# A change to a kernel

A Trainium2 kernel in Tile. Each change is traced through the code before it is run; then its result is given, and at the end why.

## The reference

~~~python
import numpy as np
import jax
import jax.numpy as jnp
def _softmax(x, axis=-1):
    return jax.nn.softmax(x, axis=axis)
def _gelu(x):
    return jax.nn.gelu(x, approximate=True)
def _silu(x):
    return jax.nn.silu(x)
def _sigmoid(x):
    return jax.nn.sigmoid(x)
def _layernorm(x, axis=-1, eps=1e-05):
    m = jnp.mean(x, axis=axis, keepdims=True)
    v = jnp.var(x, axis=axis, keepdims=True)
    return (x - m) / jnp.sqrt(v + eps)
def _scatter_add(tgt, idx, src, axis=0):
    return tgt.at[idx].add(src)
def _segment_sum(src, seg, n):
    return jax.ops.segment_sum(src, seg, n)
kernel_name = 'mk_gnn_resnorm_d1_gnn_r16_4ca5b6'
def setup_inputs(seed: int=0):
    np.random.seed(seed)
    _w = jnp.asarray
    def _rec_inputs():
        import jax
        import jax.numpy as jnp
        _gk = jax.random.key(seed)
        x = -0.0002221 + 1 * jax.random.normal(jax.random.fold_in(_gk, 1), (3125, 768), jnp.float32)
        _s = jax.random.randint(jax.random.fold_in(_gk, 2), (25000,), 0, 3125, jnp.int32)
        _d = jax.random.randint(jax.random.fold_in(_gk, 3), (25000,), 0, 3125, jnp.int32)
        _loop = jnp.arange(3125, dtype=jnp.int32)
        src = jnp.concatenate([_s, _d, _loop])
        dst = jnp.concatenate([_d, _s, _loop])
        _o = jnp.argsort(dst, stable=True)
        src = src[_o]
        dst = dst[_o]
        edge_type_3 = jax.random.randint(jax.random.fold_in(_gk, 12), (53125,), 0, 3, jnp.int32)
        return (x, src, dst, edge_type_3)
    x, src, dst, edge_type_3 = _rec_inputs()
    def _L0_gnn_setup():
        import jax, jax.numpy as jnp
        import numpy as np
        NEG_SLOPE = 0.2
        EPS = 1e-16
        N_NODES = 2048
        N_EDGES = 10000
        DIM = 768
        HEADS1 = 4
        OUT1 = DIM // HEADS1
        HEADS2 = 1
        OUT2 = DIM
        N_REL = 3
        def rgat_conv(x, W, q, k, b, src, dst, etype, heads, out_ch, n_nodes):
            xr = jnp.einsum('nd,rdf->rnf', x, W)
            oi = xr[etype, dst]
            oj = xr[etype, src]
            qi = oi @ q
            kj = oj @ k
            alpha = jax.nn.leaky_relu(qi + kj, NEG_SLOPE)
            m = jax.ops.segment_max(alpha, dst, num_segments=n_nodes)
            e = jnp.exp(alpha - m[dst])
            z = jax.ops.segment_sum(e, dst, num_segments=n_nodes)
            a = e / (z[dst] + EPS)
            msg = (a[:, :, None] * oj.reshape(-1, heads, out_ch)).reshape(-1, heads * out_ch)
            out = jax.ops.segment_sum(msg, dst, num_segments=n_nodes)
            return out + b
        key = jax.random.key(seed)
        ks = jax.random.split(key, 12)
        s = 0.02
        return {'x': jax.random.normal(ks[0], (N_NODES, DIM), dtype=jnp.float32), 'edge_index': jax.random.randint(ks[1], (2, N_EDGES), 0, N_NODES, dtype=jnp.int64), 'edge_type': jax.random.randint(ks[2], (N_EDGES,), 0, N_REL, dtype=jnp.int64), 'W1': jax.random.normal(ks[3], (N_REL, DIM, HEADS1 * OUT1), dtype=jnp.float32) * s, 'q1': jax.random.normal(ks[4], (HEADS1 * OUT1, HEADS1), dtype=jnp.float32) * s, 'k1': jax.random.normal(ks[5], (HEADS1 * OUT1, HEADS1), dtype=jnp.float32) * s, 'b1': jnp.zeros((HEADS1 * OUT1,), dtype=jnp.float32), 'W2': jax.random.normal(ks[6], (N_REL, DIM, HEADS2 * OUT2), dtype=jnp.float32) * s, 'q2': jax.random.normal(ks[7], (HEADS2 * OUT2, HEADS2), dtype=jnp.float32) * s, 'k2': jax.random.normal(ks[8], (HEADS2 * OUT2, HEADS2), dtype=jnp.float32) * s, 'b2': jnp.zeros((HEADS2 * OUT2,), dtype=jnp.float32)}
    _L0_gnn_all = _L0_gnn_setup()
    _L0_gnn_in = {k: v for k, v in _L0_gnn_all.items() if k in ('W1', 'q1', 'k1', 'b1', 'W2', 'q2', 'k2', 'b2')}
    del _L0_gnn_all
    return {'x': x, 'src': src, 'dst': dst, 'edge_type_3': edge_type_3, 'L0_gnn_W1': _L0_gnn_in['W1'], 'L0_gnn_q1': _L0_gnn_in['q1'], 'L0_gnn_k1': _L0_gnn_in['k1'], 'L0_gnn_b1': _L0_gnn_in['b1'], 'L0_gnn_W2': _L0_gnn_in['W2'], 'L0_gnn_q2': _L0_gnn_in['q2'], 'L0_gnn_k2': _L0_gnn_in['k2'], 'L0_gnn_b2': _L0_gnn_in['b2']}
def reference(x, src, dst, edge_type_3, L0_gnn_W1, L0_gnn_q1, L0_gnn_k1, L0_gnn_b1, L0_gnn_W2, L0_gnn_q2, L0_gnn_k2, L0_gnn_b2):
    import jax
    import jax.numpy as jnp
    def _L0_gnn_ref(x, edge_index, edge_type, W1, q1, k1, b1, W2, q2, k2, b2):
        import jax, jax.numpy as jnp
        import numpy as np
        NEG_SLOPE = 0.2
        EPS = 1e-16
        N_NODES = 2048
        N_EDGES = 10000
        DIM = 768
        HEADS1 = 4
        OUT1 = DIM // HEADS1
        HEADS2 = 1
        OUT2 = DIM
        N_REL = 3
        def rgat_conv(x, W, q, k, b, src, dst, etype, heads, out_ch, n_nodes):
            xr = jnp.einsum('nd,rdf->rnf', x, W)
            oi = xr[etype, dst]
            oj = xr[etype, src]
            qi = oi @ q
            kj = oj @ k
            alpha = jax.nn.leaky_relu(qi + kj, NEG_SLOPE)
            m = jax.ops.segment_max(alpha, dst, num_segments=n_nodes)
            e = jnp.exp(alpha - m[dst])
            z = jax.ops.segment_sum(e, dst, num_segments=n_nodes)
            a = e / (z[dst] + EPS)
            msg = (a[:, :, None] * oj.reshape(-1, heads, out_ch)).reshape(-1, heads * out_ch)
            out = jax.ops.segment_sum(msg, dst, num_segments=n_nodes)
            return out + b
        src, dst = (edge_index[0], edge_index[1])
        n = x.shape[0]
        h = rgat_conv(x, W1, q1, k1, b1, src, dst, edge_type, HEADS1, OUT1, n)
        h = jax.nn.elu(h)
        out = rgat_conv(h, W2, q2, k2, b2, src, dst, edge_type, HEADS2, OUT2, n)
        return out
    edge_index = jnp.stack([src, dst])
    x = _layernorm(x + _L0_gnn_ref(x, edge_index, edge_type_3, L0_gnn_W1, L0_gnn_q1, L0_gnn_k1, L0_gnn_b1, L0_gnn_W2, L0_gnn_q2, L0_gnn_k2, L0_gnn_b2), axis=-1)
    return x
_drawn_inputs = setup_inputs
def setup_inputs(seed=0):
    import zlib
    import numpy as np
    out = dict(_drawn_inputs(seed))
    spreads = {'L0_gnn_b1': (0.0, 0.1), 'L0_gnn_b2': (0.0, 0.1)}
    factors = {'L0_gnn_W1': 2.93, 'L0_gnn_q1': 8.0, 'L0_gnn_k1': 8.0, 'L0_gnn_q2': 8.0, 'L0_gnn_k2': 8.0}
    for name, (base, spread) in spreads.items():
        noise = np.random.default_rng([zlib.crc32(name.encode()), seed]).standard_normal(out[name].shape)
        drawn = base * np.exp(spread * noise) if base else spread * noise
        out[name] = jnp.asarray(drawn.astype(out[name].dtype))
    for name, factor in factors.items():
        out[name] = (out[name] * factor).astype(out[name].dtype)
    return out
~~~

## The kernel

This version passes the check below. Parts that the changes do not touch are left out, as marked.

~~~python
from contextlib import ExitStack
import concourse.bass as bass
import concourse.tile as tile
from concourse import mybir
from concourse._compat import with_exitstack
from concourse.masks import make_identity
F32 = mybir.dt.float32
F32R = mybir.dt.float32r
F16 = mybir.dt.float16
BF = mybir.dt.bfloat16
I32 = mybir.dt.int32
AF = mybir.ActivationFunctionType
# ... lines 13 to 17 left out
P = 128
# ... lines 19 to 21 left out
BIG = float(2**100)
# ... lines 23 to 28 left out
SLL = 9
# ... lines 30 to 43 left out
):
    nc = tc.nc
    N, D = x.shape
    R = layers[0]["W"].shape[0]
    E = src.shape[0]
    NB = (N + P - 1) // P
    NP = NB * P
    DT = D // P
    HALF = D // 2
    l1, l2 = layers
    H1 = l1["H"]
    F1 = D // H1
    EP = 125
    ET = E // EP
    assert EP * ET == E and D % P == 0 and H1 == 4 and l2["H"] == 1 and R == 3
    RW = D + 4
    HW = RW // 2
    CW = F1 + 1
    LL = FRONT + E + BACK
    NK = (NB - 1) * SL + SLL
    V, S, G, T = nc.vector, nc.scalar, nc.gpsimd, nc.tensor
    OOB = float(1 << 20)
    dram = ctx.enter_context(tc.tile_pool(name="fdram", bufs=1, space=DRAM))
    keep = ctx.enter_context(tc.tile_pool(name="keep", bufs=1))
# ... lines 68 to 70 left out
    tab1 = dram.tile([NP * R, RW], F32, name="ftab1")
    tab2 = dram.tile([NP * R, RW], F32, name="ftab2")
    kt1 = dram.tile([NP * R, 4], F32, name="kt1")
    xb_d = dram.tile([NP, D], F32, name="xb_d")
    w2_d = dram.tile([R * DT * P, 2 * D], F32, name="w2_d")
    ident = keep.tile([P, P], F32, name="fident")
    make_identity(nc, ident)
    row = keep.tile([P, P], F32, name="frow")
    G.iota(row, pattern=[[1, P]], base=0, channel_multiplier=0, allow_small_or_imprecise_dtypes=True)
    col = keep.tile([P, 1], F32, name="fcol")
    G.iota(col, pattern=[[0, 1]], base=0, channel_multiplier=1, allow_small_or_imprecise_dtypes=True)
    rel3 = keep.tile([P, R, 3], F32, name="rel3")
    for r in range(R):
        V.memset(rel3[:, r, :], float(r))
# ... lines 85 to 90 left out
    pall = keep.tile([P, NB, SL, H1], F32, name="pall")
    q1s = keep.tile([P, NB, H1, R, 3], BF, name="q1s")
    q2s = keep.tile([P, NB, R, 3], BF, name="q2s")
    wkq2 = keep.tile([P, R * DT, 2], F32, name="wkq2")
# ... lines 95 to 102 left out
    class Buffers:
        def __init__(self):
            w = [("W", i) for i in range(R * DT)]
# ... lines 106 to 108 left out
        def __getitem__(self, key):
            t = share[self.at[key]]
            return t if key[0] == "row" else t[:, :D]
        def want(self, *key):
            self.waiting.insert(0, key)
            self.go()
        def free(self, *key):
            self.spare.append(self.at.pop(key))
            self.go()
        def go(self):
            while self.waiting and self.spare:
                key = self.waiting.pop(0)
                self.at[key] = self.spare.pop(0)
# ... lines 122 to 129 left out
    def prepare(work, bank, wide, half):
        def tile_(dt):
            return work.tile([EP, ET], dt, name="e", bufs=6)
        di, si, ti = tile_(I32), tile_(I32), tile_(I32)
        for t, a in ((di, dst), (si, src), (ti, etype)):
            nc.scalar.dma_start(t, a.rearrange("(p t) -> p t", p=EP))
        cnt = work.tile([EP, 32], F32, name="cnt")
        V.memset(cnt, 0.0)
        pad = work.tile([P, 4, BACK // P], F32, name="pad")
        padb = work.tile([P, BACK // P], BF, name="padb")
        front = work.tile([P, 4, FRONT // P], F32, name="front")
        V.memset(pad[:, 0:3], 8192.0 * BIG)
        V.memset(pad[:, 3], -BIG)
        V.memset(front, -BIG)
# ... lines 144 to 149 stand in the diff
        dB = tile_(F32)
        V.tensor_scalar(dB, di, BIG, None, op0=ALU.mult)
        store(ed_d[1], dB)
        for a, lo_, n in ((front, 0, FRONT), (pad, FRONT + E, BACK)):
            G.dma_start(ed_d[:, lo_:lo_ + n].rearrange("r (p k) -> p r k", p=P), a)
            G.dma_start(dr_d[0, lo_:lo_ + n].rearrange("(p k) -> p k", p=P), padb[:, :n // P])
        blk = tile_(I32)
        V.tensor_single_scalar(blk, di, 7, op=ALU.logical_shift_right)
# ... lines 158 to 164 stand in the diff
                c = ed_d[1:2, FRONT:FRONT + 1]
                G.dma_start(win, bass.AP(tensor=c.tensor, offset=c.offset, ap=[[ET, EP], [1, ET + P]]))
                rx = tile_(F32)
                V.scalar_tensor_tensor(rx, si, float(R), ti, op0=ALU.mult, op1=ALU.add)
                store(ed_d[0], rx)
                yield
                tf = tile_(F32)
                V.tensor_copy(tf, ti)
                store(ed_d[2], tf)
                yield
                V.tensor_single_scalar(di, di, P - 1, op=ALU.bitwise_and)
# ... lines 176 to 178 left out
        junk = tile_(F32)
        V.tensor_tensor(junk, dB, win[:, 1:ET + 1], op=ALU.is_gt)
        V.tensor_reduce(cnt[:, 30:31], junk, AX.X, ALU.add)
        yield
        V.tensor_tensor(junk, dB, win[:, P:ET + P], op=ALU.is_equal)
        V.tensor_reduce(cnt[:, 31:32], junk, AX.X, ALU.add)
        yield
        df = tile_(F32)
        V.tensor_sub(df, dB, win[:, 1:ET + 1])
        store(ed_d[3], df)
        yield
        yield
# ... lines 191 to 197 stand in the diff
        V.tensor_sub(big[:, :NB], cf[:, 1:NB + 1], cf[:, 0:NB])
        V.tensor_scalar(big[:, :NB - 1], big[:, :NB - 1], float(CAP), None, op0=ALU.is_gt)
        V.tensor_scalar(big[:, NB - 1:NB], big[:, NB - 1:NB], float(SLL * P), None, op0=ALU.is_gt)
        V.tensor_copy(big[:, 30:32], cf[:, 30:32])
        V.memset(big[:, NB:30], 0.0)
        tot = work.tile([1, 1], F32, name="tot")
        V.tensor_reduce(tot, big, AX.X, ALU.add)
        V.tensor_copy(flag, tot)
        yield
    def transposes(psum, blocks):
        pts = []
        for i in range(DT // 2):
            pt = psum.tile([P, 2, 2 * P], F32, name=f"pt{i}", bufs=2)
            for f in range(2):
                for c, a in enumerate(blocks):
                    T.transpose(pt[:, f, c * P:(c + 1) * P], a[:, (2 * i + f) * P:(2 * i + f + 1) * P], ident)
            pts.append(pt)
        return pts
    def split_parts(work, pts, w, name="t"):
        parts = []
        for i, pt in enumerate(pts):
            H, L = (work.tile([P, 2, w if name != "t" else 2 * P], F32R, name=f"{name}{s}{i}",
                              bufs=2 if name == "t" else 1) for s in "HL")
            S.copy(H[:, :, :w], pt[:, :, :w])
# ... lines 222 to 224 left out
    def times(to, a, parts):
        w = to.shape[-1]
        n = 0
        for i, hl in enumerate(parts):
            for t in hl:
                for f in range(2):
                    T.matmul(to, a[:, 2 * i + f, :], t[:, f, :w], start=(n == 0), stop=(n == 2 * DT - 1))
                    n += 1
    def weights_kq(buf, work, psum, bank, wk, kqs, wH, wL, nodes, more):
        kqr = work.tile([P, DT, 2, H1], F32, name="kqr", bufs=1)
        for s, name in ((0, "k"), (1, "q")):
            nc.sync.dma_start(kqr[:, :, s, :], l1[name].rearrange("(t p) h -> p t h", p=P))
        V.memset(kqs.bitcast(F32), 0.0)
        kq = kqr.rearrange("p t s h -> p t (s h)")
        V.tensor_copy(kqs[:, :, 0:8], kq)
        V.tensor_sub(kqs[:, :, 8:16], kq, kqs[:, :, 0:8].bitcast(F32))
        V.memset(wk.bitcast(F32), 0.0)
        buf.go()
        more(1)
        def turn(m):
            raw = [buf["W", 2 * m + c] for c in range(2)]
            pts = transposes(psum, raw)
# ... lines 247 to 253 stand in the diff
            r, t = divmod(2 * m, DT)
            pk = bank[:, :2 * P]
            times(pk, kqs, parts)
            sm = work.tile([P, 2 * P], F32, name="sm", bufs=2)
            S.copy(sm[:16], pk[:16, :2 * P])
            return r, t, sm
        def place(r, t, sm):
# ... lines 261 to 270 stand in the diff
        got = {}
        prod = {}
        for m in range(M + 2):
            if m < M:
                got[m] = turn(m)
            nodes(m - M)
            if 0 <= m - 1 < M:
# ... lines 278 to 284 stand in the diff
            return (2 * m - 1, min(2, NB + 1 - 2 * m)) if m else (0, 1)
        def turn(m):
            b, nb = chunk(m)
            pts = transposes(psum, [buf["x", b + c] for c in range(nb)])
            for c in range(nb):
                buf.free("x", b + c)
            if m > 1:
                place(m - 2, prod.pop(m - 2))
            return split_parts(work, pts, nb * P, "t" if m else "t0")
        def product(m, parts):
# ... lines 295 to 298 left out
            S.copy(sm[:48, :w], pk[:48])
            return sm
        def place(m, sm):
            b, nb = chunk(m)
            pb = bank[:, 2 * P:]
            if m >= NCH - 2:
                pb = psum.tile([P, 2, 2 * P], F32, name="pt0", bufs=2)[:, 0, :]
            for c in range(nb):
                T.transpose(pb[:, c * 48:(c + 1) * 48], sm[:48, c * P:(c + 1) * P], ident[:48, :48])
            g = work.tile([P, 2, 48], F32, name="g48", bufs=2)
            S.copy(g[:, :nb], pb[:, :48 * nb].rearrange("p (c k) -> p c k", c=nb))
            kk = pre.tile([P, 2, R, H1], F32, name="kk", bufs=2)
            g4 = g.rearrange("p c (s r a h) -> p c s r a h", s=2, r=R, a=2)
            for c in range(nb):
                V.tensor_add(kk[:, c], g4[:, c, 0, :, 0, :], g4[:, c, 1, :, 0, :])
            (G if m < NCH - 4 else nc.sync).dma_start(
                kt1[b * P * R:(b + nb) * P * R, :].rearrange("(c p r) h -> p c r h", c=nb, r=R), kk[:, :nb])
# ... lines 316 to 369 stand in the diff
    def gather_rows(to, tab, b, j):
        i = ridx[:, b]
        if b in first_rows:
            i = rfirst[:, first_rows[b]]
        G.indirect_dma_start(out=to, out_offset=None, in_=tab, in_offset=_index(i[:, j:j + 1]),
                             bounds_check=NP * R - 1, oob_is_err=False)
    def start(b, into):
        if b not in into:
            into[b] = nc.sync.value_load(starts[0:1, b:b + 1], min_val=0, max_val=E)
        return into[b]
# ... lines 380 to 384 left out
    def a_load(pre, b):
        s = a_st[b] = {}
        r0 = start(b, regs)
        s["T"] = pre.tile([3 * SL, P], F32, name="T", bufs=2)
        nc.sync.dma_start(s["T"], at(ed_d, 0, 0, [[LL, 3], [P, SL], [1, P]], r0))
# ... lines 390 to 394 left out
    def x_load(pre, b):
        n = min(P, N - b * P)
        xs[b] = pre.tile([P, D], F32, name="xr", bufs=1)
        if n < P:
            V.memset(xs[b], 0.0)
        nc.sync.dma_start(xs[b][:n], x[b * P:b * P + n, :])
    def second_weights(r, wH, wL):
        i = slice(r * DT, (r + 1) * DT)
        w = w2_d[r * DT * P:(r + 1) * DT * P, :].rearrange("(i p) (s c f) -> p s i c f", p=P, s=2, c=2)
        for c in range(2):
            for s, o in ((0, wH), (1, wL)):
                nc.scalar.dma_start(o.bitcast(F32)[:, i, c * HW:c * HW + HALF], w[:, s, :, c])
                yield
        V.tensor_copy(wH[:, i, HALF:HW], wkq2[:, i])
        V.tensor_sub(wL[:, i, HALF:HW], wkq2[:, i], wH[:, i, HALF:HW].bitcast(F32))
    def phase1(pre, work, psum, wH, wL, qq):
        kts = [work.tile([P, SL, H1], F32, name=f"kt{i}", bufs=1) for i in range(3)]
        als = [work.tile([P, SL + 2, H1], F32, name=f"al{i}", bufs=1) for i in range(2)]
        for t in als:
            V.memset(t, 0.0)
        rows = share[:3]
        for t in rows:
            V.memset(t.rearrange("p (h f) -> p h f", h=H1)[:, :, F1:CW], 1.0)
        st = a_st
        def a_window(b):
            s = st[b]
            s["f"] = work.tile([H1 * SL, 3 * P + 1], F32, name="w", bufs=2)
            nc.sync.dma_start(s["f"], at(ed_d, 3, -P - 1, [[P, SL], [0, H1], [1, 3 * P + 1]], start(b, regs)))
        def a_index(b):
            s = st[b]
            pT = s["pi"] = psum.tile([P, 512], F32, name="pT", bufs=1)
            T.transpose(pT[:, :3 * SL], s["T"], ident[:3 * SL, :3 * SL])
        def a_index2(b):
            pT = st[b]["pi"]
            V.tensor_scalar(dl[:, b, :], pT[:, SL:2 * SL], 1.0 / BIG, -float(P * b), op0=ALU.mult, op1=ALU.add)
            inv = work.tile([P, SL], F32, name="inv", bufs=2)
            V.tensor_scalar(inv, dl[:, b, :], float(P), OOB, op0=ALU.is_ge, op1=ALU.mult)
# ... lines 432 to 444 left out
        def a_q2(b):
            s = st[b]
            pq = psum.tile([P, 2, 512], F32, name="pq", bufs=1)
            nq = H1 * R * 3
            hs = SL // 2
            for j in range(SL):
                T.matmul(pq[:, j // hs, (j % hs) * nq:(j % hs + 1) * nq], s["sT"][:, j * P:(j + 1) * P],
                         q1s[:, b].rearrange("p h r s -> p (h r s)"), start=True, stop=True)
            s["pq"] = pq
        def a_q3(b):
            s = st[b]
            pq = s["pq"]
            nq = H1 * R * 3
            hs = SL // 2
            tq = work.tile([P, SL, H1, R * 3], F32, name="tq", bufs=1)
            for c in range(2):
                V.tensor_tensor(tq[:, c * hs:(c + 1) * hs],
                                pq[:, c, :hs * nq].rearrange("p (j h k) -> p j h k", j=hs, h=H1),
                                s["oh"][:, c * hs:(c + 1) * hs, None, :].to_broadcast([P, hs, H1, R * 3]), op=ALU.mult)
            s["qe"] = work.tile([P, SL, H1], F32, name="qe", bufs=2)
            V.tensor_reduce(s["qe"], tq, AX.X, ALU.add)
        def a_alpha(b):
            s = st[b]
            a = work.tile([P, SL, H1], F32, name="a", bufs=2)
            V.tensor_add(a, s["qe"], kts[b % 3])
            s["al"] = als[b % 2]
            V.scalar_tensor_tensor(s["al"][:, 1:SL + 1, :], a, NEG_SLOPE, a, op0=ALU.mult, op1=ALU.max)
        def a_max(b):
            s = st[b]
            pa = psum.tile([P, 512], F32, name="pa", bufs=1)
            for c in range(3):
                T.transpose(pa[:H1 * SL, c * P:(c + 1) * P],
                            s["al"].rearrange("p j h -> p (j h)")[:, c * H1:(c + SL) * H1], ident)
            s["pa"] = pa
        def a_scan(b):
            s = st[b]
            pa, f = s["pa"], s["f"]
            F, B = (share[i][:H1 * SL, b % 2 * HW:b % 2 * HW + n] for i, n in ((7, 3 * P), (8, 2 * P)))
            V.tensor_tensor_scan(F, f[:, 0:3 * P], pa[:H1 * SL, :3 * P], -3e38, op0=ALU.add, op1=ALU.max)
            V.tensor_tensor_scan(B[:, ::-1], f[:, P + 1:3 * P + 1][:, ::-1], F[:, P:3 * P][:, ::-1], -3e38,
                                 op0=ALU.add, op1=ALU.max)
            s["e"] = work.tile([H1 * SL, P], F32, name="e", bufs=2)
            V.tensor_sub(s["e"], pa[:H1 * SL, P:2 * P], B[:, :P])
            S.activation(s["e"], s["e"], AF.Exp)
        def a_back(b):
            s = st[b]
            pT = s["pT"] = psum.tile([P, 512], F32, name="pT", bufs=1)
            T.transpose(pT[:, :H1 * SL], s["e"], ident[:H1 * SL, :H1 * SL])
        def a_put(b):
            pT = st.pop(b)["pT"]
            V.tensor_copy(pall[:, b].rearrange("p j h -> p (j h)"), pT[:, :H1 * SL])
        xt = {}
        b2r = share[5][:, :D]
        nc.sync.dma_start(b2r, l2["b"][None, :].to_broadcast([P, D]))
        spare = {NB - 2: dict(name="kq2", bufs=1), NB - 1: dict(name="w2hl", bufs=1)}
        def d_turn(b):
            xr = xs.pop(b)
            xt[b] = work.tile([P, 2, DT, P], F32R, **spare.get(b, dict(name="xT", bufs=2)))
            pt = psum.tile([P, 2, 512], F32, name="px", bufs=1)
            for t in range(DT):
                T.transpose(pt[:, t // 3, (t % 3) * P:(t % 3 + 1) * P], xr[:, t * P:(t + 1) * P], ident)
            p3 = pt[:, :, :3 * P]
            st["x", b] = xr, p3
        def d_split(b):
            xr, p3 = st.pop(("x", b))
            xT = xt[b].rearrange("p s (c t) n -> p s c (t n)", c=2)
            S.copy(xT[:, 0], p3)
            V.tensor_sub(xT[:, 1], p3, xT[:, 0].bitcast(F32))
            xb = share[4][:, :D]
            V.tensor_add(xb, xr, b2r)
            nc.sync.dma_start(xb_d[b * P:(b + 1) * P, :], xb)
        def d_group(b, r, c):
            po = psum.tile([P, 512], F32, name="po", bufs=2)
            xT = xt[b]
            n = 0
            for t in range(DT):
                i = r * DT + t
                sl = slice(c * HALF, (c + 1) * HALF)
                for s, w in ((0, wH), (0, wL), (1, wH)):
                    T.matmul(po[:, :HALF], xT[:, s, t, :], w[:, i, sl], start=(n == 0), stop=(n == 3 * DT - 1))
                    n += 1
            st["po", b, r, c] = po
        n_rows = []
        def d_row(b, r, c):
            po = st.pop(("po", b, r, c))
# ... lines 530 to 532 left out
            to = o.rearrange("p (h f) -> p h f", h=H1)[:, 2 * c:2 * c + 2, :F1]
            S.copy(to, po[:, :HALF].rearrange("p (h f) -> p h f", h=2))
            if c == 1:
                nc.sync.dma_start(
                    tab1[b * P * R:(b + 1) * P * R, :].rearrange("(p r) f -> p r f", r=R)[:, r, :], o)
        w2 = {}
        kq2 = work.tile([P, 2, D], F32, name="kq2", bufs=1)
        def w_load(i):
# ... lines 541 to 543 left out
            r, t = divmod(i, DT)
            w2[i] = share[3][:, :D]
            nc.sync.dma_start(w2[i], l2["W"][r, t * P:(t + 1) * P, :])
        def w_split(i):
            w = w2.pop(i)
            hl = work.tile([P, 2, D], F32R, name="w2hl", bufs=1)
            S.copy(hl[:, 0, :], w)
            V.tensor_sub(hl[:, 1, :], w, hl[:, 0, :].bitcast(F32))
            for s in range(2):
                j = work.tile([P, D], BF, name="w2j", bufs=1)
                V.scalar_tensor_tensor(j, w, 1.0, kq2[:, s, :], op0=ALU.mult, op1=ALU.mult,
                                       accum_out=wkq2[:, i, s:s + 1])
            nc.sync.dma_start(w2_d[i * P:(i + 1) * P, :].rearrange("p (s f) -> p s f", s=2), hl.bitcast(F32))
        def slots(b):
            return SLL if b == NB - 1 else SL
        a_index(0)
        a_index2(0)
        for j in range(SL):
# ... lines 562 to 570 stand in the diff
            for j in range(slots(b)):
                a_gather(b, j)
        def a_loads(b):
            a_load(pre, b)
        def a_loads2(b):
            a_load2(work, b)
# ... lines 577 to 583 stand in the diff
                 (2, a_window), (3, a_q3), (4, a_alpha), (5, a_max), (6, a_scan), (7, a_back), (8, a_put))
        last = ((-14, a_loads), (-9, a_loads2), (-9, a_index), (-8, a_index2), (-8, a_gathers), (-4, a_q), (-3, a_q2),
                (-3, a_window), (-2, a_q3), (-1, a_alpha), (0, a_max), (1, a_scan), (2, a_back), (3, a_put))
        for b in [*reversed(range(NB - 1)), NB - 1]:
            for d, f in steps if b < NB - 1 else last:
# ... lines 589 to 607 stand in the diff
                if m < 5:
                    x_load(pre, GB + 2 + m // 2)
            if m in (9, 17):
                w2s = second_weights(m // 16, wH, wL)
            if 9 <= m < 25:
                next(w2s, None)
            if 2 <= b < 2 + R * DT:
                if i == 0:
                    w_load(b - 2)
                if i == 2:
                    w_split(b - 2)
            if n < len(groups):
                d_group(*groups[n])
            if 0 < n <= len(groups):
                d_row(*groups[n - 1])
    def phase2(work, psum, wH, wL):
        bias1 = work.tile([P, D], F32, name="fbias1", bufs=1)
        nc.sync.dma_start(bias1, l1["b"][None, :].to_broadcast([P, D]))
        last_w2 = second_weights(R - 1, wH, wL)
        gs = share
# ... lines 628 to 636 left out
        def slot(k):
            if k < SLL:
                return NB - 1, k
            return divmod(k - SLL, SL)
        def gather(k):
            b, j = slot(k)
            gather_rows(gs[k % NG], tab1, b, j)
        def whole(k):
            return k < 8 and k % 2 == 1
        def high(k):
            b, j = slot(k)
            g = gs[k % NG]
            if whole(k):
                sel = work.tile([P, H1, P], F32, name="L", bufs=3)
                for h in range(H1):
                    V.tensor_scalar(sel[:, h], row, dl[:, b, j:j + 1], pall[:, b, j, h:h + 1],
                                    op0=ALU.is_equal, op1=ALU.mult)
# ... lines 654 to 656 left out
            for h in range(H1):
                c = slice(h * CW, (h + 1) * CW)
                S.activation(H[:, c], g[:, c], AF.Copy, scale=pall[:, b, j, h:h + 1])
            sel = work.tile([P, P], F32R, name="sel", bufs=4)
            (V if k % 3 == 0 else G).tensor_scalar(sel, row, dl[:, b, j:j + 1], None, op0=ALU.is_equal)
            st[k] = [sel, H]
        def low(k):
# ... lines 664 to 669 left out
            for h in range(H1):
                c = slice(h * CW, (h + 1) * CW)
                V.scalar_tensor_tensor(L[:, c], g[:, c], pall[:, b, j, h:h + 1], H[:, c].bitcast(F32),
                                       op0=ALU.mult, op1=ALU.subtract)
            st[k].append(L)
        def sums(k):
# ... lines 676 to 679 left out
            if whole(k):
                sel = st.pop(k)
                for h in range(H1):
                    c = slice(h % 2 * CW, (h % 2 + 1) * CW)
                    T.matmul(acc[:, h // 2, c], sel[:, h], gs[k % NG][:, h * CW:(h + 1) * CW], start=False,
                             stop=(k in ends2), skip_group_check=True)
                return
            sel, H, L = st.pop(k)
            for i, a in enumerate((H, L)):
                for c in range(2):
                    T.matmul(acc[:, c, :HW], sel, a[:, c * HW:(c + 1) * HW], start=(j == 0 and i == 0),
                             stop=(k in ends2 and i == 1), skip_group_check=True)
        def e_y(b):
# ... lines 693 to 695 left out
            V.tensor_scalar(rz, acc[:, :, :, F1], EPS, None, op0=ALU.add)
            V.reciprocal(rz, rz)
            y = s["y"] = work.tile([P, D], F32, name="y", bufs=1)
            for h in range(H1):
                f = slice(h * F1, (h + 1) * F1)
                V.scalar_tensor_tensor(y[:, f], acc[:, h // 2, h % 2, :F1], rz[:, h // 2, h % 2:h % 2 + 1],
                                       bias1[:, f], op0=ALU.mult, op1=ALU.add)
        def e_x(b):
            s = blk[b]
            s["ey"] = work.tile([P, D], F32, name="ey", bufs=1)
            S.activation(s["ey"], s["y"], AF.Exp)
# ... lines 707 to 710 left out
        def e_t(b):
            s = blk[b]
            pt = psum.tile([P, 2, 512], F32, name="pt", bufs=1)
            s["hT"] = work.tile([P, 2, DT, P], F32R, name="hT", bufs=2)
            for t in range(DT):
                T.transpose(pt[:, t // 3, (t % 3) * P:(t % 3 + 1) * P], s["ey"][:, t * P:(t + 1) * P], ident)
            s["pt"] = pt
        def e_s(b):
# ... lines 719 to 721 left out
            S.copy(hT[:, 0], p3)
# ... lines 723 to 727 left out
        def d_part(b, r, c, i):
            s = blk[b]
            if i == 0:
                s["po", r, c] = psum.tile([P, 512], F32, name="po", bufs=2)
            po, hT = s["po", r, c], s["hT"]
            wd = HW if c == 0 else HALF
            sl = slice(c * HW, c * HW + wd)
            for t in (2 * i, 2 * i + 1):
                for n, (k, w) in enumerate(((0, wH), (0, wL), (1, wH))):
                    T.matmul(po[:, :wd], hT[:, k, t, :], w[:, r * DT + t, sl], start=(t == 0 and n == 0),
                             stop=(t == DT - 1 and n == 2))
        def d_row(b, r, c):
            s = blk[b]
            wd = HW if c == 0 else HALF
            po = s["po", r, c]
            o = s["o"] = rows[(b * R + r) % 3] if c == 0 else s["o"]
            S.copy(o[:, c * HW:c * HW + wd], po[:, :wd])
            if c == 0:
                if r == 0:
                    s["q"] = work.tile([P, R], F32, name="q2", bufs=2)
                V.tensor_copy(s["q"][:, r:r + 1], po[:, HALF + 1:HW])
# ... lines 749 to 753 left out
        ev = {}
        def when(k, f, *a):
            ev.setdefault(k, []).append((f, a))
        LAG = 8
        first = SLL + LAG - 1
        for d, f in ((0, e_h), (1, e_t), (1, e_s), (1, e_s2)):
            when(first + d, f, order[0])
        for i, b in enumerate(order):
# ... lines 762 to 766 left out
            for m in range(SL):
                rc = divmod(m // 3, 2)
                k = e + m if i else first + 2 + m * (SL + 5) // SL
# ... lines 770 to 773 left out
        for k in range(max(ev) + 1):
# ... lines 775 to 780 left out
            if k == first:
# ... lines 782 to 787 left out
            for f, a in ev.get(k, []):
# ... lines 789 to 792 left out
    def x_load3(b):
        nc.sync.dma_start(xbs[b % len(xbs)], xb_d[b * P:(b + 1) * P, :])
    def phase3(work, psum):
# ... lines 796 to 800 left out
        gs = [work.tile([P, PART, RW], F32, name=f"G{i}", bufs=1) for i in range(NT)]
# ... lines 802 to 809 left out
        V.tensor_copy(rowp, row)
        def gather(k):
            b, j = divmod(k, SL)
# ... lines 813 to 820 left out
        def a_spread(b, i):
# ... lines 822 to 826 left out
            T.matmul(bc[:, :n], one, s["d"][:, 4 * i * P:4 * i * P + n], start=True, stop=True)
# ... lines 828 to 838 left out
        def a_q2(b):
# ... lines 840 to 842 left out
            for j in range(SL):
                T.matmul(pq[:, j * nq:(j + 1) * nq], s["sT"][:, j * P:(j + 1) * P],
# ... lines 845 to 851 left out
        def a_alpha(b):
            s = blk[b]
            a = work.tile([P, SL], F32, name="a", bufs=2)
            for i in range(PS):
                k = b * PS + i
                V.tensor_add(a[:, i * PART:(i + 1) * PART], s["qe"][:, i * PART:(i + 1) * PART], gs[k % NT][:, :, HALF])
            al = als[b % 2]
            V.scalar_tensor_tensor(al[:, 1:SL + 1], a, NEG_SLOPE, a, op0=ALU.mult, op1=ALU.max)
        def a_turn(b):
            pa = blk[b]["pa"] = psum.tile([P, 512], F32, name="pa", bufs=1)
            for c in range(3):
                T.transpose(pa[:SL, c * P:(c + 1) * P], als[b % 2][:, c:c + SL], ident)
# ... lines 864 to 873 left out
        def a_exp(b):
            e = blk[b]["e"]
            S.activation(e, e, AF.Exp)
        def a_back(b):
            s = blk[b]
            T.transpose(s["pa"][:, 3 * P:3 * P + SL], s["e"], ident[:SL, :SL])
# ... lines 880 to 887 left out
        def high(k):
            b, j = divmod(k, SL)
            g = gs[k // PART % NT][:, k % PART, :]
            p = blk[b]["p"][:, j:j + 1]
            if whole(k):
                sel = work.tile([P, P], F32, name="selp", bufs=4)
                V.tensor_scalar(sel, rowp, dl[:, b, j:j + 1], p, op0=ALU.is_equal, op1=ALU.mult)
# ... lines 895 to 897 left out
            S.activation(H, g, AF.Copy, scale=p)
            sel = work.tile([P, P], F32R, name="sel", bufs=4)
            if late(k):
                G.tensor_scalar(sel, row, dl[:, b, j:j + 1], None, op0=ALU.is_equal)
# ... lines 902 to 904 left out
        def low(k):
            if whole(k):
                return
            b, j = divmod(k, SL)
            g = gs[k // PART % NT][:, k % PART, :]
            L = work.tile([P, RW], F32R, name="L", bufs=3)
            V.scalar_tensor_tensor(L, g, blk[b]["p"][:, j:j + 1], st[k][1].bitcast(F32), op0=ALU.mult, op1=ALU.subtract)
            st[k].append(L)
        def sums(k):
            b, j = divmod(k, SL)
            sel, *parts = st.pop(k)
# ... lines 916 to 918 left out
            for i, a in enumerate(parts):
                for c in range(2):
                    T.matmul(acc[:, c, :HW], sel, a[:, c * HW:(c + 1) * HW], start=(j == 0 and i == 0),
                             stop=(k in ends and i == len(parts) - 1))
        def e_y(b):
# ... lines 924 to 930 left out
            V.scalar_tensor_tensor(yc, acc[:, :, :HALF], rz, yc, op0=ALU.mult, op1=ALU.add)
        def e_n(b):
# ... lines 933 to 935 left out
            for c in range(2):
                V.bn_stats(stats[:, c, :], y[:, c * HALF:(c + 1) * HALF])
# ... lines 938 to 941 left out
        def e_sd(b):
            sd = blk[b]["sd"]
            S.activation(sd, sd, AF.Sqrt)
        def e_low(b):
# ... lines 946 to 949 left out
            V.scalar_tensor_tensor(s["low"], s["mv"][:, 0:1], -1.0, sd, op0=ALU.mult, op1=ALU.mult)
        def e_out(b):
# ... lines 952 to 954 left out
            S.activation(y, y, AF.Identity, bias=s["low"], scale=s["sd"])
            nc.sync.dma_start(out[b * P:b * P + n, :], y[:n])
        ev = {}
        def when(k, f, *a):
            ev.setdefault(k, []).append((f, a))
        LAG = SL + 11
# ... lines 961 to 974 left out
        for k in range(max(ev) + 1):
# ... lines 976 to 979 left out
            for f, a in ev.get(k, []):
# ... lines 981 to 985 left out
    with tc.manual_schedule():
        with tc.tile_pool(name="share", bufs=1) as pool:
            share = [pool.tile([P, RW], F32, name=f"share{i}") for i in range(9)]
            two = pall.rearrange("p b j h -> p (b j h)")
            xbs = [t[:, :D] for t in share] + [two[:, i * D:(i + 1) * D] for i in range(2)]
            with tc.tile_pool(name="wbuf", bufs=1) as wbuf:
                wH = wbuf.tile([P, R * DT, D + 2], F32R, name="wH")
                wL = wbuf.tile([P, R * DT, D + 2], F32R, name="wL")
                with tc.tile_pool(name="pre", bufs=1) as pre:
                    qq = pre.tile([P, NB, H1, R], F32, name="qq")
                    with tc.tile_pool(name="work0", bufs=1) as work, tc.tile_pool(
                        name="psum0", bufs=1, space=PSUM
                    ) as psum:
                        bank = psum.tile([P, 512], F32, name="bank")
                        bits = prepare(work, bank, share[8], share[6].bitcast(BF))
                        def more(n):
                            for _ in range(n):
                                next(bits, None)
                        buf = Buffers()
                        more(1)
                        wk, kqs = (work.tile([P, DT, P], F32R, name=n) for n in ("wk", "kqs"))
                        def edges_ready():
                            more(100)
                            for b in range(2):
                                a_load(pre, b)
                        turns = nodes_kq(buf, pre, work, psum, bank, wk, kqs, wH, wL, qq, more, edges_ready)
                        weights_kq(buf, work, psum, bank, wk, kqs, wH, wL, next(turns), more)
                        next(turns)
                    with tc.tile_pool(name="work1", bufs=1) as work, tc.tile_pool(
                        name="psum1", bufs=1, space=PSUM
                    ) as psum:
                        phase1(pre, work, psum, wH, wL, qq)
                with tc.tile_pool(name="work2", bufs=1) as work, tc.tile_pool(name="psum2", bufs=1, space=PSUM) as psum:
                    phase2(work, psum, wH, wL)
            with tc.tile_pool(name="work3", bufs=1) as work, tc.tile_pool(name="psum3", bufs=1, space=PSUM) as psum:
# ... lines 1021 to 1032 left out
):
    nc = tc.nc
    N, D = x.shape
    R = layers[0]["W"].shape[0]
    E = src.shape[0]
    NB = (N + P - 1) // P
    NP = NB * P
    DT = D // P
    HALF = D // 2
    EP = 125
    ET = E // EP
    assert EP * ET == E and D % P == 0
    NS = (E + NB * P) // P + 1
# ... lines 1046 to 1048 left out
    dram = ctx.enter_context(tc.tile_pool(name="dram", bufs=1, space=DRAM))
    const = ctx.enter_context(tc.tile_pool(name="const", bufs=1))
# ... lines 1051 to 1055 left out
    row = const.tile([P, P], F32, name="row")
    nc.gpsimd.iota(row, pattern=[[1, P]], base=0, channel_multiplier=0,
# ... lines 1058 to 1063 left out
    first = const.tile([P, NS], F32, name="first")
# ... lines 1065 to 1067 left out
    def load_weights(ly):
        H = ly["H"]
        w = wpool.tile([P, DT, R, 2, HALF + 4], F32, name="w")
        kq = wpool.tile([P, DT, 2, H], F32, name="kq")
        for s, name in ((0, "k"), (1, "q")):
            nc.sync.dma_start(kq[:, :, s, :], ly[name].rearrange("(t p) h -> p t h", p=P))
        for r in range(R):
            for t in range(DT):
                nc.sync.dma_start(
                    w[:, t, r, :, 0:HALF],
# ... lines 1078 to 1080 left out
    def attention_weights(ly, w, kq, work, psum):
        H = ly["H"]
        for r in range(R):
            for t in range(DT):
                wT = work.tile([P, DT, P], F32, name="wT")
                for g in range(2):
# ... lines 1087 to 1089 left out
                    nc.scalar.copy(wT[:, 3 * g:3 * g + 3, :].rearrange("p a b -> p (a b)"), pt[:, :3 * P])
                pk = psum.tile([P, 512], F32, name="po", bufs=4)
                for f in range(DT):
                    nc.tensor.matmul(pk[:, :2 * H], wT[:, f, :], kq[:, f].rearrange("p s h -> p (s h)"),
                                     start=(f == 0), stop=(f == DT - 1))
                nc.scalar.copy(w[:, t, r, :, HALF:HALF + H], pk[:, :2 * H].rearrange("p (s h) -> p s h", s=2))
    def table_rows(ly, work):
        H = ly["H"]
        F = D // H
        rows = [work.tile([P, D + 2 * H], F32, name=f"row{i}", bufs=1) for i in range(3)]
# ... lines 1100 to 1102 left out
    def dense(ly, block, w, rows, tab, qtab, work, psum, before=None):
        H = ly["H"]
        F = D // H
        CW = HALF + H
        RW = D + 2 * H
# ... lines 1108 to 1110 left out
        for b in range(NB):
# ... lines 1112 to 1114 left out
            xb = ahead.pop(0)
            xT = work.tile([P, DT, P], F32, name="xT", bufs=2)
            for g in range(2):
# ... lines 1118 to 1120 left out
                nc.scalar.copy(xT[:, 3 * g:3 * g + 3, :].rearrange("p a b -> p (a b)"), pt[:, :3 * P])
            qt = work.tile([P, R, 4], F32, name="qt", bufs=2)
            for r in range(R):
                o = rows[n_rows % 3]
                n_rows += 1
                for c in range(2):
                    po = psum.tile([P, 512], F32, name="po", bufs=4)
                    for t in range(DT):
                        nc.tensor.matmul(po[:, :CW], xT[:, t, :], w[:, t, r, c, :CW],
                                         start=(t == 0), stop=(t == DT - 1))
                    if H == 1:
                        to, feats = o[:, c * HALF:(c + 1) * HALF], po[:, :HALF]
                    else:
                        to = o[:, c * HC * (F + 1):(c + 1) * HC * (F + 1)].rearrange(
                            "p (h f) -> p h f", h=HC)[:, :, :F]
                        feats = po[:, :HALF].rearrange("p (h f) -> p h f", h=HC)
                    nc.scalar.copy(to, feats)
                    if c == 0:
                        nc.scalar.copy(o[:, RW - H:RW], po[:, HALF:CW])
                    else:
                        got = po[:, HALF:CW]
                        nc.scalar.copy(qt[:, r, :], got if H == 4 else got.to_broadcast([P, 4]))
                nc.sync.dma_start(tab[r * NP + b * P:r * NP + (b + 1) * P, :], o)
            nc.sync.dma_start(qtab.rearrange("(r n) h -> n r h", r=R)[b * P:(b + 1) * P], qt)
    def count_edges(prep):
        srci = prep.tile([EP, ET], I32, name="srci")
        dsti = prep.tile([EP, ET], I32, name="dsti")
        eti = prep.tile([EP, ET], I32, name="eti")
        for t, a in ((dsti, dst), (srci, src), (eti, etype)):
            nc.scalar.dma_start(t, a.rearrange("(p t) -> p t", p=EP))
# ... lines 1151 to 1155 left out
        blk = prep.tile([EP, ET], I32, name="blk")
        nc.vector.tensor_single_scalar(blk, dsti, 7, op=ALU.logical_shift_right)
        erec = prep.tile([EP, ET, 4], I32, name="erec")
        nc.vector.memset(erec[:, :, 3:4], 0)
        nc.vector.scalar_tensor_tensor(erec[:, :, 0], eti, float(NP), srci, op0=ALU.mult, op1=ALU.add)
        nc.vector.scalar_tensor_tensor(erec[:, :, 1], eti, float(NP), dsti, op0=ALU.mult, op1=ALU.add)
        nc.vector.scalar_tensor_tensor(erec[:, :, 2], blk, -float(P), dsti, op0=ALU.mult, op1=ALU.add)
        oh = prep.tile([EP, NB, ET], BF, name="oh")
        nc.vector.tensor_tensor(oh, blk[:, None, :].to_broadcast([EP, NB, ET]),
                                row[:EP, :NB, None].to_broadcast([EP, NB, ET]), op=ALU.is_equal)
        s = prep.tile([EP, NB, ET], F32, name="s")
# ... lines 1167 to 1170 left out
        for g in range(1, GG):
            nc.vector.tensor_add(s4[:, :, g, :], s4[:, :, g, :],
                                 s4[:, :, g - 1, GJ - 1:GJ].to_broadcast([EP, NB, GJ]))
        cnt = prep.tile([EP, NB], F16, name="cnt")
        nc.vector.tensor_copy(cnt, s[:, :, ET - 1])
        below = prep.tile([EP, EP], F16, name="below")
# ... lines 1177 to 1180 left out
    def place_edges(prep, psum, erec, oh, s, cnt, below, ones):
        pc = psum.tile([P, 2, 64], F32, name="pc", bufs=1)
# ... lines 1183 to 1207 left out
        nc.vector.scalar_tensor_tensor(to, lo, float(NS), hi, op0=ALU.mult, op1=ALU.add)
# ... lines 1209 to 1232 left out
        nc.vector.scalar_tensor_tensor(last, sb, float(P), last, op0=ALU.mult, op1=ALU.add)
# ... lines 1234 to 1251 left out
    def edges(ly, tab, qtab, agg, work, psum):
        H = ly["H"]
        F = D // H
        RW = D + 2 * H
# ... lines 1256 to 1320 left out
        def sums(k):
            s = st[k]
            po = psum.tile([P, 2, 512], F32, name="po", bufs=2)
# ... lines 1324 to 1379 left out
        b = work.tile([P, D], F32, name="bias", bufs=1)
# ... lines 1381 to 1383 left out
    def tables(n, ly):
        RW = D + 2 * ly["H"]
# ... lines 1386 to 1388 left out
    tab1, qtab1, agg1 = tables(1, l1)
    tab2, qtab2, agg2 = tables(2, l2)
    w1, kq1 = load_weights(l1)
    with tc.tile_pool(name="prep", bufs=1) as prep, tc.tile_pool(name="dwork", bufs=2) as work, tc.tile_pool(
# ... lines 1393 to 1409 left out
    with tc.tile_pool(name="ework", bufs=2) as work, tc.tile_pool(name="epsum", bufs=2, space=PSUM) as psum:
        w2, kq2 = load_weights(l2)
        edges(l1, tab1, qtab1, agg1, work, psum)
    with tc.tile_pool(name="dwork2", bufs=2) as work, tc.tile_pool(name="dpsum2", bufs=2, space=PSUM) as psum:
# ... lines 1414 to 1430 left out
    with tc.tile_pool(name="ework2", bufs=2) as work, tc.tile_pool(name="epsum2", bufs=2, space=PSUM) as psum:
        edges(l2, tab2, qtab2, agg2, work, psum)
    with tc.tile_pool(name="fwork", bufs=3) as work:
# ... lines 1434 to 1485 left out
~~~

## The check

Each version is built for the chip and then run in the instruction-level simulator with its race detector on. The run must end, and the outputs must be finite and agree with the reference within bounds. A version can fail by a data race, a semaphore race, a deadlock, NaN or inf, wrong values, a read of memory that it has not written, or a refusal by the build. The simulator fills memory that was never written with NaN and refuses most reads of bytes that still belong to an earlier tile. Tile gives a tile its slot at its first write; tiles of one tag take their slots in the order in which the code first writes them, while other ready work may be reordered; a deadlock over slots is found when the kernel is built.

## Change 1, to the kernel above

~~~diff
--- before.py
+++ after.py
@@ -144,6 +144,8 @@
         V.memset(padb, 0.0)
         ones = work.tile([EP, 1], F32, name="ones")
         V.memset(ones, 1.0)
+        half_b = work.tile([EP, 32], F32, name="half_b")
+        V.tensor_scalar(half_b, row[:EP, :32], -0.5, None, op0=ALU.add)
         yield
         def store(to, t):
             G.dma_start(to[FRONT:FRONT + E].rearrange("(p t) -> p t", p=EP), t)
@@ -158,7 +160,7 @@
         bb, junk, dr = (half[:EP, i * ET:(i + 1) * ET] for i in range(3))
         V.tensor_copy(bb, blk)
         for b in range(NB + 1):
-            V.tensor_scalar(junk, bb, float(b), 0.0, op0=ALU.is_lt, op1=ALU.add, accum_out=cnt[:, b:b + 1])
+            S.activation(junk, bb, AF.Sign, bias=half_b[:, b:b + 1], scale=-1.0, accum_out=cnt[:, b:b + 1])
             yield
             if b == 10:
                 win = wide[:EP, :ET + P]
@@ -191,7 +193,8 @@
         pc = bank[:, :2 * P]
         T.matmul(pc[:1, :32], ones, cnt, start=True, stop=True)
         cf = work.tile([1, 32], F32, name="cf")
-        V.tensor_copy(cf, pc[:1, :32])
+        V.tensor_copy(cf[:, 30:32], pc[:1, 30:32])
+        V.tensor_scalar(cf[:, :30], pc[:1, :30], 0.5, 0.5 * E, op0=ALU.mult, op1=ALU.add)
         V.tensor_copy(starts, cf)
         yield
         big = work.tile([1, 32], F32, name="big")
@@ -247,7 +250,7 @@
             for c in range(2):
                 i = 2 * m + c
                 S.copy(wH[:, i, :D], raw[c])
-                (V if i % 3 == 2 else G).tensor_sub(wL[:, i, :D], raw[c], wH[:, i, :D].bitcast(F32))
+                G.tensor_sub(wL[:, i, :D], raw[c], wH[:, i, :D].bitcast(F32))
                 buf.free("W", i)
             return split_parts(work, pts, 2 * P)
         def product(m, parts):
@@ -261,10 +264,10 @@
             pb = bank[:, 2 * P:]
             for c in range(2):
                 T.transpose(pb[:, c * 16:(c + 1) * 16], sm[:16, c * P:(c + 1) * P], ident[:16, :16])
-            g = work.tile([P, 2, 16], F32, name="g16", bufs=2)
-            V.tensor_copy(g, pb[:, :32].rearrange("p (c k) -> p c k", c=2))
+            g = pb[:, :32].rearrange("p (c k) -> p c k", c=2)
             w = work.tile([P, 2, 8], F32, name="w8", bufs=2)
-            V.tensor_add(w, g[:, :, 0:8], g[:, :, 8:16])
+            V.tensor_copy(w, g[:, :, 0:8])
+            V.tensor_add(w, w, g[:, :, 8:16])
             V.tensor_copy(wk[:, t:t + 2, r * 8:r * 8 + 8], w)
             V.tensor_sub(wk[:, t:t + 2, 24 + r * 8:32 + r * 8], w, wk[:, t:t + 2, r * 8:r * 8 + 8].bitcast(F32))
         M = R * DT // 2
@@ -278,7 +281,6 @@
                 prod[m - 1] = product(m - 1, got.pop(m - 1))
             if 0 <= m - 2 < M:
                 place(*prod.pop(m - 2))
-            more(1)
     def nodes_kq(buf, pre, work, psum, bank, wk, kqs, wH, wL, qq, more, edges_ready):
         NCH = NB // 2 + 1
         def chunk(m):
@@ -316,54 +318,23 @@
             for c in range(nb):
                 (G if m < NCH - 4 else V).tensor_add(qq[:, b + c].rearrange("p h r -> p r h"), g4[:, c, 0, :, 1, :],
                                                      g4[:, c, 1, :, 1, :])
-        def first(i):
-            g, i = divmod(i, 3)
-            r, c = divmod(g, 2)
-            if i == 0 and c == 0:
-                buf.want("row", r)
-            if i == 0:
-                po[g] = psum.tile([P, 512], F32, name="po", bufs=1)
-            tH, tL = got[0][i]
-            for t in (2 * i, 2 * i + 1):
-                for n, (a, w) in enumerate(((tH, wH), (tH, wL), (tL, wH))):
-                    T.matmul(po[g][:, :HALF], a[:, t % 2, :], w[:, r * DT + t, c * HALF:(c + 1) * HALF],
-                             start=(t == 0 and n == 0), stop=(t == DT - 1 and n == 2))
-            if i < 2:
-                return
-            o = buf["row", r]
-            if c == 0:
-                G.memset(o.rearrange("p (h f) -> p h f", h=H1)[:, :, F1:CW], 1.0)
-            S.copy(o.rearrange("p (h f) -> p h f", h=H1)[:, 2 * c:2 * c + 2, :F1],
-                   po.pop(g)[:, :HALF].rearrange("p (h f) -> p h f", h=2))
-            if c == 1:
-                nc.scalar.dma_start(tab1[:P * R, :].rearrange("(p r) f -> p r f", r=R)[:, r, :], o)
-                buf.free("row", r)
         got = {}
         prod = {}
-        po = {}
-        left = iter(range(6 * R))
-        def fill(n):
-            for _, i in zip(range(n), left):
-                first(i)
         def begin(m):
             if m in (-5, 0):
                 got[len(got)] = turn(len(got))
-            fill(early.get(m, 0))
-        early = {-4: 1, -3: 1, -2: 1, -1: 1, 0: 2, 1: 1}
         yield begin
-        fills = [0] + [1] * 12 + [2, 0]
         for m in range(1, NCH + 2):
             if m >= NCH:
                 place(m - 2, prod.pop(m - 2))
             elif m > 1:
                 got[m] = turn(m)
-            fill(fills[m])
             if 0 <= m - 1 < NCH:
                 prod[m - 1] = product(m - 1, got[m - 1])
             more(3)
             if m == NCH - 3:
                 edges_ready()
-                x_load(pre, 1)
+                x_load(pre, 0)
         yield
     ends = {min((b + 1) * SL, NK) - 1 for b in range(NB)}
     regs = {}
@@ -562,9 +533,9 @@
             a_gather(0, j)
         for b in range(2):
             a_load2(work, b)
-        d_turn(1)
-        d_split(1)
-        x_load(pre, 2)
+        d_turn(0)
+        d_split(0)
+        x_load(pre, 1)
         to = [q1s.rearrange("p b h r s -> p b (h r) s")[:, :, :, i] for i in range(3)]
         split3(to, qq.rearrange("p b h r -> p b (h r)"), work, [P, NB, H1 * R])
         def a_gathers(b):
@@ -577,7 +548,7 @@
         def x_next(b):
             x_load(pre, b)
         GB = NB - 4
-        groups = [(b, r, c) for b in range(1, GB) for r in range(R) for c in range(2)]
+        groups = [(b, r, c) for b in range(GB) for r in range(R) for c in range(2)]
         groups += [(b, r, c) for r in range(R) for b in range(GB, NB) for c in range(2)]
         ev = {}
         steps = ((-9, a_loads), (-9, a_loads2), (-6, a_index), (-5, a_index2), (-5, a_gathers), (1, a_q), (2, a_q2),
@@ -589,19 +560,14 @@
                 d += 2 * (d >= 4 and b < 8)
                 if 6 * b + d >= 0:
                     ev.setdefault(6 * b + d, []).append((f, b))
-        for b in range(2, GB + 1):
-            for d, f, o in ((-8, d_turn, 0), (-7, d_split, 0), (-7, x_next, 1)):
+        for b in range(1, GB + 1):
+            for d, f, o in ((-2, d_turn, 0), (-1, d_split, 0), (-1, x_next, 1)):
                 ev.setdefault(6 * b + d, []).append((f, b + o))
-        for n in range(max(ev) + 1):
+        for n in range(max(*ev, len(groups)) + 1):
             for f, b in ev.get(n, ()):
                 f(b)
             b, i = divmod(n, 6)
-            if n == 2:
-                nc.sync.dma_start(share[3][:, :D], x[:P, :])
-            if n == 8:
-                V.tensor_add(share[4][:, :D], share[3][:, :D], b2r)
-                nc.sync.dma_start(xb_d[:P, :], share[4][:, :D])
-            m = n - 6 * (GB - 1)
+            m = n - 6 * GB
             if m in (1, 3, 5):
                 d_turn(GB + 1 + m // 2)
                 d_split(GB + 1 + m // 2)
~~~

### Trace

1. The diff, hunk by hunk.
 - prepare: new tile `half_b` [125,32] F32 in work0, made on V from `row`.
 - Count loop: V `is_lt` becomes S `Sign` with accumulator into `cnt[:, b:b+1]`; `junk` (BF, in share[6]) is now written by S.
 - `cf`: columns 30:32 copied, columns 0:30 rescaled from PSUM `pc`.
 - weights turn: every `wL` subtraction goes to G.
 - weights place: `g16` tile dropped, V reads `pb` directly.
 - weights loop: `more(1)` dropped.
 - nodes_kq: `first`, `fill`, psum0 tag `po` and the "row" wants dropped; `x_load(pre, 0)`.
 - phase1: block 0 joins `groups`; the event offsets, loop bound, `m` base and the special xb_d write for block 0 change.

2. `half_b`. `V.tensor_scalar(half_b, row[:EP, :32], -0.5, None, op0=ALU.add)` reads `row`, which the iota with step 1 wrote before prepare ran. So `half_b[:, b] = b - 0.5` on 125 partitions. It is written before the first yield, so before any S read. It costs 128 B per partition; the two dropped `g16` buffers gave back 2 x 128 B in the same pool. This closes.

3. Count values. The Trainium skill's ScalarE page gives func(scale*in + bias), so each element is sign(b - 0.5 - bb). With integer bb from 0 to 24 (exact in BF) the argument is never 0.
 - b=0: all -1, so each partition gives -425 and the sum is -53125. `cf` is 0.5*(-53125) + 26562.5 = 0, correct.
 - b=10: C edges below, so 2C - 53125, giving C.
 - b=25: all +1, 53125, giving 53125.
 All sums are below 2^24 and the halves are exact in fp32. Is Sign(0) ever needed? No, because of the half offset.

4. Which columns are rescaled? The loop writes 0..25; 26..29 keep the memset 0 and become 26562.5. `starts` copies them, but `start(b, regs)` indexes only b to 24, and `big` uses `cf[:, 1:NB + 1]`, that is up to 25, then memsets `NB:30`. Columns 30 and 31 are the raw checks and are copied unscaled before `big[:, 30:32]` uses them. All 32 columns of `cf` are written before `V.tensor_copy(starts, cf)`. No column is unwritten.

5. Operand legality. Input and `junk` are SBUF BF, bias is a [125,1] F32 SBUF pointer, scale an immediate, accumulator F32: all allowed for ScalarE. Sign is in the skill's list of 1-ULP functions. The accumulator target was zeroed by V, so it gives the same value whether it overwrites or adds. `cnt` now passes between V and S; these are tile accesses whose cross-engine waits Tile generates. The later matmul reads `cnt` after all writers in program order. `bb` is written by V before S reads it.

6. weights place. `V.tensor_copy(w, g[:, :, 0:8])` and `V.tensor_add(w, w, g[:, :, 8:16])` each have at most one PSUM input. That matters because a second PSUM tensor input on VectorE reads as zeros, per the skill's PSUM page. The old form added two halves of an SBUF tile; the new one splits them properly. Is `pb` overwritten too soon? The next transposes into `bank[:, 2 * P:]` come in the next `place`, after these reads, and the view is still of tile `bank`, so the dependency is seen. The in-place add is element for element at equal addresses.

7. `G.tensor_sub(wL...)`: all three operands are SBUF (`raw` from share, wH, wL), legal on GpSimd. `buf.free` may start a load into that share tile; that is a write after a tracked G read. Closes.

8. Progress of prepare. Dropped: 11 `more(1)` calls (M=9, m 0..10). Remaining: one at setup, one in weights_kq, three for each nodes m=1..10 (NCH=13), then `edges_ready` at m=10 runs `more(100)`. The loop has 26 yields plus about a dozen printed ones, so the generator ends inside `more(100)`, before `a_load(pre, b)` reads ed_d and `starts`. Does the late use of `bank[:, :2 * P]` for `pc` break a group? It falls after `product(m - 1)` has issued its whole group and its `S.copy` of pk, so its start flag clears no open sum. Which share tiles Buffers hands out is in left-out lines; prepare already overlapped node loads before, and tile tracking orders any reuse.

9. nodes_kq without `first`. `begin` still turns 0 at -5 and 1 at 0. `got[0]` feeds `product(0)` at m=1. `po`, `left`, `early` and `fills` have no remaining printed reader. With no "row" wants, fewer share buffers are held, so x and W loads only get slots more easily. No wait loses its producer.

10. Who writes what block 0 lost? tab1 rows of block 0: now `d_row(0, r, c)`. The ones columns: `rows = share[:3]`, memset in phase1 before any d_row. xb_d[:P]: `d_split(0)` does `V.tensor_add(xb, xr, b2r)` and stores; `b2r` is loaded by the DMA printed above `d_turn`. kt1 and qq for block 0 still come from `place`. The left-out lines at the top of `d_row` choose `o`; the printed stores use b generically.

11. phase1 events, GB=21. `x_load(pre, 0)` before phase1; `d_turn(0)`, `d_split(0)`, `x_load(pre, 1)`. With bufs=1 for "xr", the new tile follows the last reader `d_split(0)`.
 - b=1: d_turn at n=4, d_split and x_next(2) at 5, first group of block 1 at n=6.
 - b=10: 58, 59; groups 60..65.
 - b=21: 124, 125; x_next(22) at 125; groups from n=126.
 "xT" has two slots: xT[b] is written at 6b-2 while xT[b-1] is read until 6b-1; xT[b-2] ended at 6b-7. No slot cycle.

12. The tail, `m = n - 6 * GB`, base 126. m=1 (127): d_turn(22), x_load(23); group (22,0,0) is n=128. m=3 (129): block 23, group at 130, x_load(24). m=5 (131): block 24, group at 132. xT[22] needs xT[20]'s slot, last read at n=125. Block 23 takes tag kq2 and 24 takes w2hl; `w_split` last runs at b=19, n=116. Each is free in time.

13. Weight overwrite. r=0 tail groups run at n=126..133; `second_weights(0)` starts at m=9, n=135. r=1 runs at 134..141; its overwrite starts at m=17, n=143. Each generator needs five `next` calls: m=9..13 and 17..21. The last iteration must reach m=21, n=147.

14. Loop bound. Groups: 21*6 + 3*4*2 = 150. `max(*ev, len(groups)) + 1` gives n to at least 150, so `d_row(*groups[149])` runs at n=150, and m reaches 24. Were the old bound kept, the last event at about 147 would have dropped rows; the new bound closes that. r=2 is overwritten in phase2 by `last_w2`, after n=149.

15. Removed share[3] and share[4] traffic at n=2 and 8: share[3] is next written by `w_load(0)` at n=12, and share[4] by d_split. Nothing reads the removed data.

16. Weighing. No fault was found. The riskiest new access is the S accumulation into `cnt`, whose sign sums must turn back into counts; `V.tensor_scalar(cf[:, :30], pc[:1, :30], 0.5, 0.5 * E, ...)` closes it exactly. Next is the loop tail, closed by the bound with `len(groups)`. The forecast is a pass; residual doubt lies in the left-out Buffers and `d_row` lines.

Verdict before the run: it passes the check (chance of passing: 88 in 100).

### Result

The version passed the check.

## Why change 1 passed

A near version produced NaN or inf:

~~~text
NonfiniteError: ftab1_62 has 4632 nan elements, 4.6875% of the runs that the gather moves
~~~

From that version to this one:

~~~diff
--- before.py
+++ after.py
@@ -564,5 +564,5 @@
             for d, f, o in ((-2, d_turn, 0), (-1, d_split, 0), (-1, x_next, 1)):
                 ev.setdefault(6 * b + d, []).append((f, b + o))
-        for n in range(max(ev) + 1):
+        for n in range(max(*ev, len(groups)) + 1):
             for f, b in ev.get(n, ()):
                 f(b)
~~~

The change moves block 0 into `groups`, so the list has 21·6 + 3·4·2 = 150 entries and `d_row(*groups[149])` needs n = 150. The last event is `a_put` of block 24, at 6·24 + 3 = 147; block 23 ends at 6·23 + 8 = 146. `for n in range(max(*ev, len(groups)) + 1):` runs n from 0 to 150, so every group is both formed and stored.

The near version has `range(max(ev) + 1)` and stops at n = 147, whose `d_row` is that of `groups[146]`. The rows for entries 147 to 149 are lost: (23, 2, 1), (24, 2, 0) and (24, 2, 1). The store to `tab1` sits under `if c == 1:`, so the relation-2 rows of blocks 23 and 24, 2·128 rows, are never written and stay NaN.

The message agrees: RW is 768 + 4 = 772 and 4632 = 6·772, and 4.6875% is 6 of 128 runs. One gather met six unwritten rows of `ftab1`. The rule comes from the code (the loop count) and from the check's statement that unwritten memory is NaN.

The trace in hindsight. The forecast was right. Step 14 decided it: it counted 150 groups against a last event at 147 and said the old bound "would have dropped rows", which the near version's run confirms. Two steps have false words. Step 11 says "xT[b] is written at 6b-2". `d_turn` only makes the tile and transposes into `pt`; the first write is `S.copy(xT[:, 0], p3)` in `d_split`, at 6b-1. Its slot conclusion still holds, since block b-2 was last read at 6b-7. Step 8 counts "about a dozen" printed yields beside the loop's 26 in `prepare`, but the printed code has nine; its conclusion holds, since 26 + 9 = 35 printed yields exceed the 32 printed calls made before `more(100)`. Steps 8 and 10 rested partly on left-out lines, in `Buffers` and at the top of `d_row`; the pass settles those doubts for the simulator. On a chip: not run.

To carry over. When a change adds work items to a software-pipelined loop whose bound is the last event, count the items plus the stage lag (here 150 groups, stored one trip later) against that bound, and check which stores the last trips hold.
